# Pacing of the x loads in quarters on the sync queue, and a single-step swap of the group statistics

A Trainium2 kernel in raw Bass, reviewed for correctness before it was run.

## The reference

~~~python
import numpy as np
import jax
import jax.numpy as jnp
def _softmax(x, axis=-1):
    return jax.nn.softmax(x, axis=axis)
def _gelu(x):
    return jax.nn.gelu(x, approximate=True)
def _silu(x):
    return jax.nn.silu(x)
def _sigmoid(x):
    return jax.nn.sigmoid(x)
def _layernorm(x, axis=-1, eps=1e-05):
    m = jnp.mean(x, axis=axis, keepdims=True)
    v = jnp.var(x, axis=axis, keepdims=True)
    return (x - m) / jnp.sqrt(v + eps)
def _scatter_add(tgt, idx, src, axis=0):
    return tgt.at[idx].add(src)
def _segment_sum(src, seg, n):
    return jax.ops.segment_sum(src, seg, n)
kernel_name = 'mk_conv_preact_d1_conv_nchw256_r4_735293'
def setup_inputs(seed: int=0):
    np.random.seed(seed)
    _w = jnp.asarray
    def _rec_inputs():
        import jax
        import jax.numpy as jnp
        _gk = jax.random.key(seed)
        x = -0.0002091 + 1 * jax.random.normal(jax.random.fold_in(_gk, 1), (32, 64, 56, 56), jnp.float32)
        return x
    x = _rec_inputs()
    def _L0_conv_setup():
        import jax, jax.numpy as jnp
        import numpy as np
        B, CIN, COUT, H, W, K, KH, KW = (32, 64, 64, 56, 56, 4, 3, 3)
        STRIDE, PAD = ((1, 1), [(1, 1), (1, 1)])
        key = jax.random.key(seed)
        ks = jax.random.split(key, 8)
        s_w = 1.0 / np.sqrt(CIN * KH * KW)
        return {'x': jax.random.normal(ks[0], (B, CIN, H, W), jnp.float32), 'weight': jax.random.normal(ks[1], (K, COUT, CIN, KH, KW), jnp.float32) * s_w, 'bias': jax.random.normal(ks[2], (K, COUT), jnp.float32) * s_w, 'fc1_w': jax.random.normal(ks[3], (K, CIN), jnp.float32) / np.sqrt(CIN), 'fc1_b': jax.random.normal(ks[4], (K,), jnp.float32) * 0.01, 'fc2_w': jax.random.normal(ks[5], (K, K), jnp.float32) / np.sqrt(K), 'fc2_b': jax.random.normal(ks[6], (K,), jnp.float32) * 0.01}
    _L0_conv_all = _L0_conv_setup()
    _L0_conv_in = {k: v for k, v in _L0_conv_all.items() if k in ('weight', 'bias', 'fc1_w', 'fc1_b', 'fc2_w', 'fc2_b')}
    del _L0_conv_all
    return {'x': x, 'L0_conv_weight': _L0_conv_in['weight'], 'L0_conv_bias': _L0_conv_in['bias'], 'L0_conv_fc1_w': _L0_conv_in['fc1_w'], 'L0_conv_fc1_b': _L0_conv_in['fc1_b'], 'L0_conv_fc2_w': _L0_conv_in['fc2_w'], 'L0_conv_fc2_b': _L0_conv_in['fc2_b']}
def reference(x, L0_conv_weight, L0_conv_bias, L0_conv_fc1_w, L0_conv_fc1_b, L0_conv_fc2_w, L0_conv_fc2_b):
    import jax
    import jax.numpy as jnp
    def _L0_conv_ref(x, weight, bias, fc1_w, fc1_b, fc2_w, fc2_b):
        import jax, jax.numpy as jnp
        import numpy as np
        B, CIN, COUT, H, W, K, KH, KW = (32, 64, 64, 56, 56, 4, 3, 3)
        STRIDE, PAD = ((1, 1), [(1, 1), (1, 1)])
        pooled = x.mean(axis=(2, 3))
        a = jax.nn.relu(jnp.einsum('bc,kc->bk', pooled, fc1_w) + fc1_b)
        att = jax.nn.softmax(jnp.einsum('bk,jk->bj', a, fc2_w) + fc2_b, axis=1)
        agg_w = jnp.einsum('bk,koihw->boihw', att, weight)
        agg_b = att @ bias
        def conv_one(xi, wi):
            return jax.lax.conv_general_dilated(xi[None], wi, window_strides=STRIDE, padding=PAD, dimension_numbers=('NCHW', 'OIHW', 'NCHW'))[0]
        out = jax.vmap(conv_one)(x, agg_w)
        return out + agg_b[:, :, None, None]
    def _gn(v, G=32, eps=1e-05):
        B_, C_, H_, W_ = v.shape
        g = v.reshape(B_, G, C_ // G, H_, W_)
        m = jnp.mean(g, axis=(2, 3, 4), keepdims=True)
        s = jnp.var(g, axis=(2, 3, 4), keepdims=True)
        return ((g - m) / jnp.sqrt(s + eps)).reshape(v.shape)
    def _ln_c(v, eps=1e-06):
        m = jnp.mean(v, axis=1, keepdims=True)
        s = jnp.var(v, axis=1, keepdims=True)
        return (v - m) / jnp.sqrt(s + eps)
    def _ln_t(v, eps=1e-05):
        m = jnp.mean(v, axis=-1, keepdims=True)
        s = jnp.var(v, axis=-1, keepdims=True)
        return (v - m) / jnp.sqrt(s + eps)
    def _to_tokens(v):
        B_, C_, H_, W_ = v.shape
        return v.reshape(B_, C_, H_ * W_).transpose(0, 2, 1)
    def _from_tokens(t, like):
        B_, C_, H_, W_ = like.shape
        return t.transpose(0, 2, 1).reshape(B_, C_, H_, W_)
    x = x + _L0_conv_ref(_gn(x), L0_conv_weight, L0_conv_bias, L0_conv_fc1_w, L0_conv_fc1_b, L0_conv_fc2_w, L0_conv_fc2_b)
    return x
_drawn_inputs = setup_inputs
def setup_inputs(seed=0):
    import zlib
    import numpy as np
    out = dict(_drawn_inputs(seed))
    spreads = {}
    factors = {'L0_conv_bias': 3.014,
     'L0_conv_fc1_w': 8.0,
     'L0_conv_fc1_b': 8.0,
     'L0_conv_fc2_w': 8.0,
     'L0_conv_fc2_b': 8.0}
    for name, (base, spread) in spreads.items():
        noise = np.random.default_rng([zlib.crc32(name.encode()), seed]).standard_normal(out[name].shape)
        drawn = base * np.exp(spread * noise) if base else spread * noise
        out[name] = jnp.asarray(drawn.astype(out[name].dtype))
    for name, factor in factors.items():
        out[name] = (out[name] * factor).astype(out[name].dtype)
    return out
~~~

## The kernel before

This version passed the check below.

Parts that the change does not touch are left out, as marked.

~~~python
import concourse.bass as bass
from concourse import mybir
from concourse.alu_op_type import AluOpType as ALU
from contextlib import ExitStack
B, C, H, W, K, TAPS = 32, 64, 56, 56, 4, 9
PAIRS = B // 2
P = 2 * C
PIX = H * W
CENTRE = 4
REGION = H // 2
ROWS = 7
GROUPS = REGION // ROWS
GN = ROWS * W
HALF = REGION * W
SLOTS = 3
SPLIT = HALF + 2 * GN + W
LAST_ROWS = (8, 8, 7, 5)
TAP_ORDERS = ((4, 3, 5, 0, 1, 2, 6, 7, 8), (4, 3, 5, 6, 7, 8, 0, 1, 2))
CHUNK = 448
CHUNKS = PIX // CHUNK
PIECES = ((0, 2), (2, 4), (4, 6), (6, 7))
PIECE_OF = (0, 0, 1, 1, 2, 2, 3)
GATE = 1
XSCALE = 512.0
WLIMIT = 32768.0
EPS = 1e-5
ROOT_BITS = float(0x5F3759DF)
DOWN = 2.0 ** -40
FC1, BIAS, B1, FC2 = 0, K, 2 * K, 3 * K
SMALL = FC2 + K * (K + 1)
ONE, RANGE, WEIGHTS = K, K + 1, K + 2
SUMS = K + 2
TURNED = (2, 3, 0, 1)
X_RING = 4
WARM_PRODUCTS = (38, 8, 10, 5, 5, 4, 3)
EARLY = 4
GROUPED = 8
SUMS_AT = ((1, 2, 6), (1, 2, 2), (1, 2, 2), (1, 1, 8), (1, 0, 8), (1, 0, 1), (0, 2, 6), (0, 2, 4), (1, 0, 2))
SUMS_LATER = (1, 0, TAPS)
LED = 7
PART_ORDER = ((0, 0), (0, 1), (1, 0), (1, 1), (0, 2), (1, 2), (2, 0), (2, 1), (2, 2))
PARTS = tuple(slice(3 * row * C, 3 * (row + 1) * C) for row in (1, 0, 2))
def band(p, g, r):
    rows = LAST_ROWS if p == PAIRS - 1 else GROUPS * (ROWS,)
    at = sum(rows[:g])
    if r == 0:
        row = rows[-1] + at if g < GROUPS - 1 else 0
    else:
        row = REGION + at
    return row, rows[g], at * W
def mixed(p):
    return len(PARTS) * min(p + 1, EARLY) + (1 + p + 1 - EARLY if p >= EARLY else 0)
def mixtures(p):
    return len(PARTS) * min(p + 1, EARLY) + max(0, p + 1 - EARLY)
def shares(p, n=0):
    return n * K - max(0, n - 2) if p == 0 else K * (mixtures(p - 1) + n) - 1
def lows(p):
    return p + len(PARTS)
def dynamic_conv(nc, x, w_t, small, out):
    fp32, fp16 = mybir.dt.float32, mybir.dt.float16
    ACT, AX = mybir.ActivationFunctionType, mybir.AxisListType
    x_d = x.rearrange("(p i) c h w -> p (i c) (h w)", i=2)
    out_d = out.rearrange("(p i) c h w -> p (i c) (h w)", i=2)
    ctx = ExitStack()
    with ctx:
        def sb(name, shape, dt=fp32):
            return ctx.enter_context(nc.sbuf_tensor(name, shape, dt))
        def ps(name):
            return ctx.enter_context(nc.psum_tensor(name, [P, 512], fp32))
        def sem(name):
            return ctx.enter_context(nc.semaphore(name))
        x_sb = [sb(f"x{i}", [P, PIX]) for i in range(X_RING)]
        xh = [sb(f"xh{i}", [P, PIX], fp16) for i in range(2)]
        xl = [sb(f"xl{i}", [P, PIX], fp16) for i in range(2)]
        o_sb = [[sb(f"o{i}{r}", [P, HALF]) for r in range(2)] for i in range(2)]
        w_sb = sb("w_sb", [P, K, TAPS * C])
        mix = sb("mix", [P, TAPS * C])
# ... lines 78 to 88 left out
        wbound = sb("wbound", [P, 1])
        stats = sb("stats", [P, 2, CHUNKS * 6])
        own = sb("own", [P, 2])
        mv = sb("mv", [P, 2])
        guess = sb("guess", [P, 1])
        vhalf = sb("vhalf", [P, 1])
        square = sb("square", [P, 1])
        part_guess = sb("part_guess", [P, 1])
        series = sb("series", [P, 1])
        diff = sb("diff", [P, 1])
        newton = sb("newton", [P, 1])
        better = sb("better", [P, 1])
        rstd = sb("rstd", [P, 1])
        fdiff = sb("fdiff", [P, K])
        sums = sb("sums", [P, SUMS])
        prod = sb("prod", [P, K, K + 1])
        logit = sb("logit", [P, K])
        nmax = sb("nmax", [P, 1])
        ex = sb("ex", [P, K])
        exsum = sb("exsum", [P, 1])
        stdx = sb("stdx", [P, 1])
        rsum = sb("rsum", [P, 1])
        wrange = sb("wrange", [P, 1])
        bprod = sb("bprod", [P, K])
        bsum = sb("bsum", [P, 1])
        gm = [sb(f"gm{i}", [P, 1]) for i in range(2)]
        std = [sb(f"std{i}", [P, 1]) for i in range(2)]
        xsc = [sb(f"xsc{i}", [P, 1]) for i in range(2)]
        xof = [sb(f"xof{i}", [P, 1]) for i in range(2)]
        wsc = [sb(f"wsc{i}", [P, 1]) for i in range(2)]
        par = [sb(f"par{i}", [P, 2]) for i in range(2)]
        crossed = [sb(f"crossed{i}", [P, 2]) for i in range(2)]
        acc = [[ps(f"acc{t}{r}") for r in range(2)] for t in range(SLOTS)]
        tiny = [ps(f"tiny{m}") for m in range(2)]
        s_small = sem("s_small")
        s_weights = [sem(f"s_weights{n}") for n in range(2)]
        s_range = sem("s_range")
        s_std = sem("s_std")
        s_rstd = sem("s_rstd")
        s_const = sem("s_const")
        s_warm = sem("s_warm")
        s_wsquares = sem("s_wsquares")
        s_wnorms = sem("s_wnorms")
        x_piece = [sem(f"x_piece{n}") for n in range(len(PIECES))]
        x_in = [sem(f"x_in{i}") for i in range(X_RING)]
        dch = sem("dch")
        gch = sem("gch")
        s_chunk = sem("s_chunk")
        s_eps = sem("s_eps")
        s_most = sem("s_most")
        s_stats = sem("s_stats")
        s_other = sem("s_other")
        s_sums = sem("s_sums")
        s_norm = sem("s_norm")
        s_fc1 = sem("s_fc1")
        s_bound = sem("s_bound")
        s_logit = sem("s_logit")
        s_wsc = sem("s_wsc")
        s_exp = sem("s_exp")
        s_part = sem("s_part")
        s_share = sem("s_share")
        s_bias = sem("s_bias")
        s_mix = sem("s_mix")
        s_wh = sem("s_wh")
        s_wl = sem("s_wl")
        s_xn = [sem(f"s_xn{half}") for half in range(2)]
        s_xh = [sem(f"s_xh{half}") for half in range(2)]
        s_quarter = [sem(f"s_quarter{n}") for n in range(4)]
        s_strip = sem("s_strip")
        s_scaled = sem("s_scaled")
        s_xl = [sem(f"s_xl{half}") for half in range(2)]
        s_xl_first = sem("s_xl_first")
        s_par = sem("s_par")
        s_outp = [sem(f"s_outp{i}") for i in range(2)]
        s_conv = sem("s_conv")
        s_res = sem("s_res")
        s_res_last = sem("s_res_last")
        stored = [[sem(f"stored{i}{r}") for r in range(2)] for i in range(2)]
        def rows_of(t, half):
            return t[:, half * HALF:(half + 1) * HALF]
        halves = (slice(0, C), slice(C, P))
        last_pair = PAIRS - 1
        def high_inputs_made(engine, p, half):
            if p < EARLY:
                for n in (2 * half, 2 * half + 1):
                    engine.wait_ge(s_quarter[n], p + 1)
            else:
                engine.wait_ge(s_xh[half], p - EARLY + 1)
        def upper_rows(p, g):
            row, rows, at = band(p, g, 0)
            return out_d[p][:, row * W:(row + rows) * W], o_sb[p % 2][0][:, at:at + rows * W]
        def lower_rows(p, m, g):
            row, rows, at = band(p, g, 1)
            return out_d[p][halves[m], row * W:(row + rows) * W], o_sb[p % 2][1][halves[1 - m], at:at + rows * W]
        block = ctx.enter_context(nc.Block())
        @block.sync
        def _(sp):
            def first_load(p, half):
                pixels = slice(half * HALF, (half + 1) * HALF)
                sp.dma_start(x_sb[p][:, pixels], x_d[p, :, pixels]).then_inc(x_in[p], 16)
            def load_quarter(p, n):
                for half in range(2):
                    sp.wait_ge(s_xl[half], p - X_RING + 1)
                pixels = slice(n * HALF // 2, (n + 1) * HALF // 2)
                sp.dma_start(x_sb[p % X_RING][:, pixels], x_d[p, :, pixels]).then_inc(x_in[p % X_RING], 16)
            def cross_params(p):
                i = p % 2
                sp.wait_ge(s_par, p + 1)
                for m in range(2):
                    sp.dma_start(crossed[i][halves[1 - m], :], par[i][halves[m], :]).then_inc(s_outp[i], 16)
            def store_group(p, g):
                i, n = p % 2, GROUPS * p + g
                sp.wait_ge(s_res, 2 * n + 1)
                sp.dma_start(*upper_rows(p, g)).then_inc(stored[i][0], 16)
                sp.wait_ge(s_res, 2 * n + 2)
                for m in range(2):
                    sp.dma_start(*lower_rows(p, m, g)).then_inc(stored[i][1], 16)
            for n, (first, end) in enumerate(PIECES):
                pixels = slice(first * CHUNK, end * CHUNK)
                sp.dma_start(x_sb[0][:, pixels], x_d[0, :, pixels]).then_inc(x_piece[n], 16)
            sp.wait_ge(x_piece[GATE], 16)
            for n, ks in enumerate((slice(0, 2), slice(2, K))):
                sp.dma_start(w_sb[:, ks, :], w_t[:, ks, :]).then_inc(s_weights[n], 16)
            sp.wait_ge(s_weights[0], 16)
            for p in range(1, X_RING):
                for half in range(2):
                    first_load(p, half)
            cross_params(0)
            for p in range(PAIRS):
                for g in range(GROUPS if p < last_pair else GROUPS - 1):
                    store_group(p, g)
                    if g == 2 and p < last_pair:
                        cross_params(p + 1)
                    if p + X_RING < PAIRS:
                        load_quarter(p + X_RING, g)
            i, g = last_pair % 2, GROUPS - 1
            sp.wait_ge(s_res, 2 * GROUPS * PAIRS - 1)
            sp.dma_start(*upper_rows(last_pair, g)).then_inc(stored[i][0], 16)
            sp.wait_ge(s_res_last, 1)
            sp.dma_start(*lower_rows(last_pair, 0, g)).then_inc(stored[i][1], 16)
            for i in range(2):
                for r in range(2):
                    sp.wait_ge(stored[i][r], 16 * (1 + r) * GROUPS * PAIRS // 2)
        @block.gpsimd
        def _(pool):
            nc.gpsimd.memset(ones[:], 1.0)
            nc.gpsimd.memset(half_power[:], 0.5)
            nc.gpsimd.memset(scale[:], 1.0 / DOWN / WLIMIT)
            nc.gpsimd.memset(sums[:], 1.0 / C)
            nc.gpsimd.memset(eye[:], 0.0).then_inc(s_const, 1)
            pool.wait_ge(s_const, 1)
            nc.gpsimd.affine_select(out=eye[:], in_=eye[:], compare_op=ALU.not_equal, fill=1.0, base=0,
                                    pattern=[[-1, C]], channel_multiplier=1).then_inc(s_const, 1)
            pool.wait_ge(s_const, 2)
            nc.gpsimd.affine_select(out=eye[:], in_=eye[:], compare_op=ALU.not_equal, fill=1.0, base=-C,
                                    pattern=[[-1, C]], channel_multiplier=1).then_inc(s_const, 1)
            pool.wait_ge(s_small, 16)
            nc.gpsimd.tensor_scalar(b1_part[:], small_sb[:, B1:B1 + K], 1.0 / C, None,
                                    ALU.mult).then_inc(s_const, 1)
            pool.wait_ge(s_const, 4)
            def second_low_inputs(p):
                pool.wait_ge(s_xn[1], p + 1)
                high_inputs_made(pool, p, 1)
                pool.wait_ge(s_xl[0], p + 1)
                if p >= 2:
                    pool.wait_ge(s_conv, 2 * GROUPS * (p - 1))
                i = p % 2
                for start, end, done in ((HALF, SPLIT, s_xl_first), (SPLIT, PIX, s_xl[1])):
                    nc.gpsimd.tensor_tensor(xl[i][:, start:end], x_sb[p][:, start:end], xh[i][:, start:end],
                                            ALU.subtract).then_inc(done, 1)
            pool.wait_ge(s_wsquares, 1)
            nc.gpsimd.tensor_tensor(wnorms[:], wsquares[:], half_power[:], ALU.pow).then_inc(s_wnorms, 1)
            for p in range(EARLY):
                second_low_inputs(p)
        @block.vector
        def _(dve):
            LINKS = 5
            def link(n, ins):
                ins.then_inc(dch, 1)
                dve.wait_ge(dch, n)
            swap = [n ^ 1 for n in range(32)]
            def swap_stats(p, first, end):
                columns = slice(6 * first, 6 * end)
                return nc.vector.stream_shuffle(stats[:, 1, columns], stats[:, 0, columns], swap)
            def chunk_stats(p, start=0, end=CHUNKS):
                for t in range(start, end):
                    if p == 0:
                        dve.wait_ge(x_piece[PIECE_OF[t]], 16)
                    elif t == start:
                        dve.wait_ge(x_in[p % X_RING], 64 * (p // X_RING) + 32 * (p % X_RING != 0))
                    if p >= 1 and t == 0:
                        dve.wait_ge(s_norm, p)
                    if p == 0 and t == CHUNKS - 1:
                        dve.wait_ge(s_most, 1)
                        dve.wait_ge(s_eps, 1)
                        swap_stats(0, 0, CHUNKS - 1).then_inc(s_other, 1)
                    ins = nc.vector.bn_stats(stats[:, 0, 6 * t:6 * t + 6], x_sb[p % X_RING][:, t * CHUNK:(t + 1) * CHUNK])
                    if t == 0:
                        ins.then_inc(s_chunk, 1)
                    elif t == 2:
                        dve.wait_ge(s_chunk, p + 1)
                        nc.vector.tensor_scalar(stats[:, 0, 2:3], stats[:, 0, 2:3], EPS * PIX, None,
                                                ALU.add).then_inc(s_eps, 1)
                    elif p == 0 and t == CHUNKS - 2:
                        ins.then_inc(s_most, 1)
                if end == CHUNKS:
                    ins.then_inc(s_stats, 1)
            def swap_last_stats(p):
                dve.wait_ge(s_stats, p + 1)
                if p >= 1:
                    dve.wait_ge(s_eps, p + 1)
                swap_stats(p, CHUNKS - 1 if p == 0 else 0, CHUNKS).then_inc(s_other, 1)
            def group_stats(p):
                tt, ts, stt = nc.vector.tensor_tensor, nc.vector.tensor_scalar, nc.vector.scalar_tensor_tensor
                n, i = 8 * p, p % 2
                def glink(n, ins):
                    ins.then_inc(gch, 1)
                    dve.wait_ge(gch, n)
                nc.vector.bn_aggr(own[:], stats[:, 0, :]).then_inc(gch, 1)
                dve.wait_ge(s_other, p + 2)
                glink(n + 2, nc.vector.bn_aggr(mv[:], stats[:].rearrange("p a b -> p (a b)")))
                var = mv[:, 1:2]
                ts(guess[:].bitcast(mybir.dt.int32), var.bitcast(mybir.dt.int32), -0.5, ROOT_BITS, ALU.mult,
                   ALU.add).then_inc(gch, 1)
                ts(vhalf[:], var, -0.5, None, ALU.mult)
                tt(diff[:], own[:, 0:1], mv[:, 0:1], ALU.subtract).then_inc(gch, 1)
                dve.wait_ge(gch, n + 4)
                stt(out=square[:], in0=guess[:], scalar=guess[:], in1=var, op0=ALU.mult, op1=ALU.mult).then_inc(gch, 1)
                ts(part_guess[:], guess[:], 0.375, None, ALU.mult)
                dve.wait_ge(gch, n + 5)
                stt(out=series[:], in0=square[:], scalar=-10.0 / 3.0, in1=square[:], op0=ALU.add,
                    op1=ALU.mult).then_inc(gch, 1)
                if p >= 2:
                    for half in range(2):
                        dve.wait_ge(s_xn[half], p - 1)
                ts(gm[i][:], mv[:, 0:1], 1.0, None, ALU.mult)
                dve.wait_ge(gch, n + 6)
                stt(out=better[:], in0=series[:], scalar=5.0, in1=part_guess[:], op0=ALU.add,
                    op1=ALU.mult).then_inc(gch, 1)
                if p == 0:
                    dve.wait_ge(s_const, 4)
                    dve.wait_ge(s_small, 16)
                ts(fdiff[:], small_sb[:, FC1:FC1 + K], diff[:], None, ALU.mult)
                dve.wait_ge(gch, n + 7)
                glink(n + 8, stt(out=newton[:], in0=better[:], scalar=better[:], in1=vhalf[:], op0=ALU.mult, op1=ALU.mult))
                stt(out=rstd[:], in0=newton[:], scalar=1.5, in1=better[:], op0=ALU.add, op1=ALU.mult).then_inc(s_rstd, 1)
                dve.wait_ge(s_rstd, p + 1)
                if p >= 1:
                    dve.wait_ge(s_fc1, 2 * p)
                deviation = dict(in0=var, scalar=1.0 / WLIMIT, in1=rstd[:], op0=ALU.mult, op1=ALU.mult)
                if p >= 1:
                    stt(out=std[i][:], **deviation).then_inc(s_std, 1)
                stt(out=sums[:, 0:K], in0=fdiff[:], scalar=rstd[:], in1=b1_part[:], op0=ALU.mult, op1=ALU.add)
                if p == 0:
                    stt(out=sums[:, RANGE:RANGE + 1], **deviation).then_inc(s_sums, 1)
                else:
                    dve.wait_ge(s_std, p)
                    dve.wait_ge(s_bound, 1)
                    tt(sums[:, RANGE:RANGE + 1], std[i][:], wbound[:], ALU.add).then_inc(s_sums, 1)
                ts(xsc[i][:], rstd[:], XSCALE, None, ALU.mult)
                ts(xof[i][:], mv[:, 0:1], -XSCALE, rstd[:], ALU.mult, ALU.mult).then_inc(s_norm, 1)
                if p == 0:
                    stt(out=std[0][:], **deviation)
                if 1 <= p < PAIRS - 1:
                    chunk_stats(p + 1, 0, 1)
            def logits(p):
# ... lines 355 to 362 left out
            def scale_step(p, k):
                n, i = LINKS * p, p % 2
                if k == 0:
                    nc.vector.tensor_reduce(exsum[:], ex[:], AX.X, ALU.add).then_inc(dch, 1)
                elif k == 1:
                    dve.wait_ge(dch, n + 3)
                    nc.vector.scalar_tensor_tensor(out=stdx[:], in0=std[i][:], scalar=WLIMIT, in1=exsum[:],
                                                   op0=ALU.mult, op1=ALU.mult).then_inc(dch, 1)
                    total = tiny[i][:, RANGE:RANGE + 1]
                    if p == 0:
                        dve.wait_ge(s_range, 1)
                        nc.vector.scalar_tensor_tensor(
                            out=wrange[:], in0=tiny[1][:, WEIGHTS:WEIGHTS + 1], scalar=total, in1=exsum[:],
                            op0=ALU.add, op1=ALU.mult).then_inc(dch, 1)
                    else:
                        nc.vector.tensor_scalar(wrange[:], total, exsum[:], None, ALU.mult).then_inc(dch, 1)
                elif k == 2:
                    dve.wait_ge(dch, n + 5)
                    nc.vector.reciprocal(wsc[i][:], wrange[:]).then_inc(s_wsc, 1)
            def share(p, k, part, done):
                columns = dict(out=mix[:, part], in0=w_sb[:, k, part])
                if done > shares(p):
                    dve.wait_ge(s_part, done)
                if k == 0:
                    ins = nc.vector.tensor_scalar(**columns, scalar1=ex[:, 0:1], scalar2=None, op0=ALU.mult)
                else:
                    ins = nc.vector.scalar_tensor_tensor(**columns, scalar=ex[:, k:k + 1], in1=mix[:, part],
                                                         op0=ALU.mult, op1=ALU.add)
                ins.then_inc(s_part, 1)
            def add_residual():
                centre = mix[:, CENTRE * C:(CENTRE + 1) * C]
                nc.vector.scalar_tensor_tensor(out=centre, in0=eye[:], scalar=stdx[:], in1=centre,
                                               op0=ALU.mult, op1=ALU.add).then_inc(s_mix, 1)
            def mixture(p):
# ... lines 397 to 399 left out
                for k in range(K):
                    share(p, k, slice(0, TAPS * C), done + k)
                    scale_step(p, k)
                    params_step(p, k)
                dve.wait_ge(s_part, done + K)
                add_residual()
            def last_quarter(p):
                i = p % 2
                dve.wait_ge(s_norm, p + 1)
                if p >= 2:
                    dve.wait_ge(s_conv, 2 * GROUPS * (p - 1))
                pixels = slice(3 * HALF // 2, PIX)
                nc.vector.tensor_scalar(xh[i][:, pixels], x_sb[p][:, pixels], xsc[i][:], xof[i][:], ALU.mult,
                                        ALU.add).then_inc(s_quarter[3], 1)
            def first_mixture():
# ... lines 415 to 439 left out
            def mixture_in_parts(p):
                dve.wait_ge(s_exp, p + 1)
                dve.wait_ge(s_wh, mixed(p - 1))
                for n, part in enumerate(PARTS):
# ... lines 444 to 446 left out
                    for k in range(K):
                        share(p, k, part, done + k)
                        if n == 0:
                            scale_step(p, k)
                        elif n == 1:
                            params_step(p, k)
                    if n == 0:
# ... lines 454 to 471 left out
            def low_inputs(p, half):
# ... lines 473 to 475 left out
                if p >= 2:
                    dve.wait_ge(s_conv, 2 * GROUPS * (p - 1))
                nc.vector.tensor_tensor(rows_of(xl[i], half), rows_of(x_sb[p % X_RING], half),
                                        rows_of(xh[i], half), ALU.subtract).then_inc(s_xl[half], 1)
            def normalise(p, half):
                high_inputs_made(dve, p, half)
                i = p % 2
                v = rows_of(x_sb[p % X_RING], half)
                nc.vector.tensor_scalar(v, v, xsc[i][:], xof[i][:], ALU.mult, ALU.add).then_inc(s_xn[half], 1)
            def params_step(p, k):
                n, i = LINKS * p, p % 2
                if k == 0:
# ... lines 488 to 490 left out
                    if p == 0:
                        nc.vector.tensor_scalar(par[0][:, 0:1], tiny[1][:, WEIGHTS:WEIGHTS + 1], total, 1.0 / XSCALE,
                                                ALU.add, ALU.mult)
                    else:
                        nc.vector.tensor_scalar(par[i][:, 0:1], total, 1.0 / XSCALE, None, ALU.mult)
                    nc.vector.tensor_tensor(bprod[:], ex[:], small_sb[:, BIAS:BIAS + K], ALU.mult).then_inc(s_bias, 1)
                elif k == 1:
                    nc.vector.reciprocal(rsum[:], exsum[:])
                    dve.wait_ge(s_bias, 2 * p + 1)
                    nc.vector.tensor_reduce(bsum[:], bprod[:], AX.X, ALU.add).then_inc(s_bias, 1)
                elif k == 2:
                    dve.wait_ge(s_bias, 2 * p + 2)
                    nc.vector.tensor_scalar(par[i][:, 1:2], bsum[:], rsum[:], gm[i][:], ALU.mult,
                                            ALU.add).then_inc(s_par, 1)
            def normalise_first_quarter():
                dve.wait_ge(s_quarter[0], 1)
                v = x_sb[0][:, 0:HALF // 2]
                nc.vector.tensor_scalar(v, v, xsc[0][:], xof[0][:], ALU.mult, ALU.add).then_inc(s_scaled, 1)
            nc.vector.memset(warm[:], 0.0).then_inc(s_warm, 1)
# ... lines 510 to 517 left out
            low_inputs(0, 0)
            chunk_stats(1, 1, CHUNKS)
            swap_last_stats(1)
            group_stats(1)
            for p in range(1, EARLY):
# ... lines 523 to 526 left out
                low_inputs(p, 0)
                chunk_stats(p + 1, 1, CHUNKS)
                swap_last_stats(p + 1)
                group_stats(p + 1)
            for p in range(EARLY, PAIRS):
                logits(p)
                if p + 1 < PAIRS:
                    chunk_stats(p + 1, 1, 2)
                mixture(p)
                if p + 1 < PAIRS:
                    chunk_stats(p + 1, 2, 5)
                low_weights(p)
                if p <= LED:
                    normalise(p, 0)
                if p + 1 < PAIRS:
                    chunk_stats(p + 1, 5, CHUNKS)
                low_inputs(p, 0)
                low_inputs(p, 1)
                if p + 1 < PAIRS:
                    swap_last_stats(p + 1)
                    group_stats(p + 1)
            i, n = last_pair % 2, GROUPS * PAIRS - 1
            dve.wait_ge(s_outp[i], 32 * (last_pair // 2 + 1))
            dve.wait_ge(s_conv, 2 * n + 2)
            _, rows, at = band(last_pair, GROUPS - 1, 1)
            nc.vector.tensor_scalar(o_sb[i][1][:, at:HALF], acc[n % SLOTS][1][:, 0:rows * W], crossed[i][:, 0:1],
                                    crossed[i][:, 1:2], ALU.mult, ALU.add).then_inc(s_res_last, 1)
        @block.scalar
        def _(act):
            def normalise(p, half):
                i = p % 2
                act.wait_ge(s_xh[half], p - EARLY + 1)
                v = rows_of(x_sb[p % X_RING], half)
                nc.scalar.activation(v, v, ACT.Identity, bias=xof[i][:], scale=xsc[i][:]).then_inc(s_xn[half], 1)
            def normalise_quarter(p, n):
                i = p % 2
                act.wait_ge(s_quarter[n], p + 1)
                v = x_sb[p][:, n * HALF // 2:(n + 1) * HALF // 2]
                ins = nc.scalar.activation(v, v, ACT.Identity, bias=xof[i][:], scale=xsc[i][:])
                if n % 2 == 1:
                    ins.then_inc(s_xn[n // 2], 1)
            def high_quarter(p, n):
                i = p % 2
                act.wait_ge(s_norm, p + 1)
                if p >= 2:
                    act.wait_ge(s_conv, 2 * GROUPS * (p - 1))
                pixels = slice(n * HALF // 2, (n + 1) * HALF // 2)
                nc.scalar.activation(xh[i][:, pixels], x_sb[p][:, pixels], ACT.Identity,
                                     bias=xof[i][:], scale=xsc[i][:]).then_inc(s_quarter[n], 1)
            def first_high(first, end, done):
                act.wait_ge(s_norm, 1)
                pixels = slice(first * GN, end * GN)
                nc.scalar.activation(xh[0][:, pixels], x_sb[0][:, pixels], ACT.Identity,
                                     bias=xof[0][:], scale=xsc[0][:]).then_inc(done, 1)
            def high_from_x(p, half):
                i = p % 2
                act.wait_ge(s_norm, p + 1)
                if p >= 2:
                    act.wait_ge(s_conv, 2 * GROUPS * (p - 1))
                nc.scalar.activation(rows_of(xh[i], half), rows_of(x_sb[p % X_RING], half), ACT.Identity,
                                     bias=xof[i][:], scale=xsc[i][:]).then_inc(s_xh[half], 1)
            def high_weights(p):
# ... lines 589 to 593 left out
                high, mixed_w = (t.rearrange("p (r n) -> p r n", r=3) for t in (wh[i], mix))
                for rows in (slice(1, 2), slice(0, 3, 2)) if p == EARLY else (slice(0, 3),):
                    nc.scalar.activation(high[:, rows], mixed_w[:, rows], ACT.Copy, scale=wsc[i][:]).then_inc(s_wh, 1)
            def high_weights_part(p, n):
                i = p % 2
                if n == 0:
# ... lines 600 to 603 left out
                    if p >= 2:
                        act.wait_ge(s_conv, 2 * GROUPS * (p - 1))
                else:
                    act.wait_ge(s_part, shares(p, n + 1))
                part = PARTS[n]
# ... lines 609 to 620 left out
            def results(p, g, regions=range(2)):
                i, n = p % 2, GROUPS * p + g
                for r in regions:
                    if g == 0:
                        if r == 0:
                            act.wait_ge(s_par, p + 1)
                        else:
                            act.wait_ge(s_outp[i], 32 * (p // 2 + 1))
                        if p == 0:
# ... lines 630 to 679 left out
            normalise(4, 1)
            for p in range(4, PAIRS):
                if p > LED:
                    results(p - 1, 3)
                if p + 1 < PAIRS:
                    if p < LED:
                        high_from_x(p + 1, 0)
# ... lines 687 to 693 left out
                        normalise(p + 1, 1)
                    else:
                        high_from_x(p + 1, 0)
                        exponentials(p + 1)
# ... lines 698 to 703 left out
                        results(p, 2)
                else:
                    for g in range(GROUPS - 1):
                        results(p, g)
# ... lines 708 to 711 left out
        def _(pe):
# ... lines 713 to 727 left out
            def products(p, g, weights, inputs, steps=range(TAPS), start=False, stop=False):
                i, n = p % 2, GROUPS * p + g
                for step in steps:
                    for r in range(2):
                        for m in range(2):
                            tap = TAP_ORDERS[r if g == GROUPS - 1 else 0][step]
                            kh, kw = tap // 3, tap % 3
                            row, rows, _ = band(p, g, r)
                            r0 = row + kh - 1
                            top, bottom = max(0, -r0), min(rows, H - r0)
                            left, right = max(0, 1 - kw), min(W, W + 1 - kw)
                            pixels = acc[n % SLOTS][r][halves[m ^ r], 0:rows * W].rearrange("p (r c) -> p r c", c=W)
                            window = inputs[i].rearrange("p (r c) -> p r c", c=W)[
                                halves[m], r0 + top:r0 + bottom, left + kw - 1:right + kw - 1]
                            ins = nc.tensor.matmul(pixels[:, top:bottom, left:right],
                                                   weights[i][halves[m], tap * C:(tap + 1) * C], window,
                                                   start=start and step == 0, stop=stop and step == TAPS - 1)
                        if stop and step == TAPS - 1:
                            ins.then_inc(s_conv, 1)
            def high(p, g, steps=range(TAPS)):
                products(p, g, wh, xh, steps, start=True)
            def low(p, g, kind):
                weights, inputs = (wl, wh)[kind], (xh, xl)[kind]
                at = SUMS_AT[p] if p < len(SUMS_AT) else SUMS_LATER
                if at[:2] == (kind, g) and p + 1 < PAIRS:
                    products(p, g, weights, inputs, range(at[2]), stop=kind == 1)
                    image_sums(p + 1)
                    products(p, g, weights, inputs, range(at[2], TAPS), stop=kind == 1)
                else:
                    products(p, g, weights, inputs, stop=kind == 1)
            def slot_free(p, g):
# ... lines 759 to 775 left out
            for n in range(len(PARTS)):
                steps = range(3 * n, 3 * n + 3)
                pe.wait_ge(s_wh, n + 1)
                for g in range(SLOTS):
                    if (n, g) == (0, 0):
                        pe.wait_ge(s_strip, 2)
                    elif (n, g) == (0, 1):
                        pe.wait_ge(s_quarter[1], 1)
                        pe.wait_ge(s_quarter[2], 1)
                    elif (n, g) == (0, 2):
                        pe.wait_ge(s_quarter[3], 1)
                    elif (n, g) == (1, 0):
                        pe.wait_ge(s_quarter[0], 1)
                    high(0, g, steps)
                pe.wait_ge(s_wl, n + 1)
                for g in range(SLOTS):
                    products(0, g, wl, xh, steps)
            for p in range(GROUPED):
                for n, g in PART_ORDER if 1 <= p < EARLY else ():
                    if n == 0:
                        slot_free(p, g)
                    if g == 0:
                        pe.wait_ge(s_wh, mixed(p - 1) + n + 1)
                    if (n, g) == (0, 0):
                        pe.wait_ge(s_quarter[0], p + 1)
                        pe.wait_ge(s_quarter[2], p + 1)
                    elif (n, g) == (0, 1):
                        pe.wait_ge(s_quarter[1], p + 1)
                    elif (n, g) == (0, 2):
# ... lines 805 to 818 left out
                if p >= 1:
                    pe.wait_ge(s_wl, lows(p))
                    for g in range(SLOTS):
                        low(p, g, 0)
                pe.wait_ge(s_xl[0], p + 1)
                pe.wait_ge(*((s_xl_first, p + 1) if p < EARLY else (s_xl[1], p + 1)))
                for g in range(SLOTS):
                    if g == 2:
                        pe.wait_ge(s_xl[1], p + 1)
                    low(p, g, 1)
                g = GROUPS - 1
# ... lines 830 to 837 left out
            for first in range(0, GROUPS, 2):
# ... lines 839 to 843 left out
                for g in (first, first + 1):
                    for half in range(2):
                        pe.wait_ge(s_xl[half], p + 1)
                    low(p, g, 1)
            for p in range(GROUPED + 1, PAIRS):
# ... lines 849 to 851 left out
                for g in range(GROUPS):
# ... lines 853 to 857 left out
                    if g == 0:
                        for half in range(2):
                            pe.wait_ge(s_xl[half], p + 1)
                    low(p, g, 1)
def kernel(x, L0_conv_weight, L0_conv_bias, L0_conv_fc1_w, L0_conv_fc1_b, L0_conv_fc2_w, L0_conv_fc2_b):
# ... lines 863 to 870 left out
    arrays = {
        "x": np.ascontiguousarray(x),
        "w_t": np.concatenate([w, w[:, turned]], axis=0),
        "small": np.ascontiguousarray(np.concatenate([
            np.tile(np.asarray(L0_conv_fc1_w).T, (2, 1)),
            np.concatenate([bias, bias[:, turned]], axis=0),
            np.tile(np.asarray(L0_conv_fc1_b)[None], (P, 1)),
            np.concatenate([np.tile(rows.reshape(1, K * (K + 1)), (C, 1)) for rows in (fc2, fc2[turned])], axis=0),
# ... lines 879 to 881 left out
    ins = [nc.dram_tensor(n, a.shape, mybir.dt.from_np(a.dtype), kind="ExternalInput").ap()
           for n, a in arrays.items()]
    out = nc.dram_tensor("out", (B, C, H, W), mybir.dt.float32, kind="ExternalOutput").ap()
# ... lines 885 to 888 left out
~~~

## The change

The change spreads the loads of x so that they do not crowd the DMA engines while parameters and stores need them. Every pair after the first is now loaded in four quarters. The sync engine holds back some of the new quarters until one issued two earlier has landed, and for the early pairs most of the refill moves behind the pair's last store. The statistics of pair 0 also lose their early partial swap, so each pair does one stream_shuffle and `s_other` counts one per pair.

~~~diff
--- before.py
+++ after.py
@@ -134,9 +134,8 @@
         dch = sem("dch")
         gch = sem("gch")
         s_chunk = sem("s_chunk")
         s_eps = sem("s_eps")
-        s_most = sem("s_most")
         s_stats = sem("s_stats")
         s_other = sem("s_other")
         s_sums = sem("s_sums")
         s_norm = sem("s_norm")
@@ -182,16 +181,16 @@
             return out_d[p][halves[m], row * W:(row + rows) * W], o_sb[p % 2][1][halves[1 - m], at:at + rows * W]
         block = ctx.enter_context(nc.Block())
         @block.sync
         def _(sp):
-            def first_load(p, half):
-                pixels = slice(half * HALF, (half + 1) * HALF)
-                sp.dma_start(x_sb[p][:, pixels], x_d[p, :, pixels]).then_inc(x_in[p], 16)
             def load_quarter(p, n):
-                for half in range(2):
-                    sp.wait_ge(s_xl[half], p - X_RING + 1)
+                if p >= X_RING:
+                    for half in range(2):
+                        sp.wait_ge(s_xl[half], p - X_RING + 1)
                 pixels = slice(n * HALF // 2, (n + 1) * HALF // 2)
                 sp.dma_start(x_sb[p % X_RING][:, pixels], x_d[p, :, pixels]).then_inc(x_in[p % X_RING], 16)
+            def quarter_landed(p, n):
+                sp.wait_ge(x_in[p % X_RING], 64 * (p // X_RING - (p % X_RING == 0)) + 16 * (n + 1))
             def cross_params(p):
                 i = p % 2
                 sp.wait_ge(s_par, p + 1)
                 for m in range(2):
@@ -209,19 +208,30 @@
             sp.wait_ge(x_piece[GATE], 16)
             for n, ks in enumerate((slice(0, 2), slice(2, K))):
                 sp.dma_start(w_sb[:, ks, :], w_t[:, ks, :]).then_inc(s_weights[n], 16)
             sp.wait_ge(s_weights[0], 16)
-            for p in range(1, X_RING):
-                for half in range(2):
-                    first_load(p, half)
+            for n in range(4):
+                load_quarter(1, n)
             cross_params(0)
+            for p in range(2, X_RING):
+                for n in range(4):
+                    if n >= 2:
+                        quarter_landed(p, n - 2)
+                    else:
+                        quarter_landed(p - 1, n + 2)
+                    load_quarter(p, n)
             for p in range(PAIRS):
                 for g in range(GROUPS if p < last_pair else GROUPS - 1):
                     store_group(p, g)
                     if g == 2 and p < last_pair:
                         cross_params(p + 1)
-                    if p + X_RING < PAIRS:
-                        load_quarter(p + X_RING, g)
+                    if p + X_RING < PAIRS and (p >= GROUPED or g == 2):
+                        load_quarter(p + X_RING, 0 if p < GROUPED else g)
+                if p < GROUPED:
+                    for n in range(1, 4):
+                        if n >= 2:
+                            quarter_landed(p + X_RING, n - 2)
+                        load_quarter(p + X_RING, n)
             i, g = last_pair % 2, GROUPS - 1
             sp.wait_ge(s_res, 2 * GROUPS * PAIRS - 1)
             sp.dma_start(*upper_rows(last_pair, g)).then_inc(stored[i][0], 16)
             sp.wait_ge(s_res_last, 1)
@@ -266,47 +276,37 @@
             def link(n, ins):
                 ins.then_inc(dch, 1)
                 dve.wait_ge(dch, n)
             swap = [n ^ 1 for n in range(32)]
-            def swap_stats(p, first, end):
-                columns = slice(6 * first, 6 * end)
-                return nc.vector.stream_shuffle(stats[:, 1, columns], stats[:, 0, columns], swap)
             def chunk_stats(p, start=0, end=CHUNKS):
                 for t in range(start, end):
                     if p == 0:
                         dve.wait_ge(x_piece[PIECE_OF[t]], 16)
                     elif t == start:
-                        dve.wait_ge(x_in[p % X_RING], 64 * (p // X_RING) + 32 * (p % X_RING != 0))
+                        dve.wait_ge(x_in[p % X_RING], 64 * (p // X_RING + (p % X_RING != 0)))
                     if p >= 1 and t == 0:
                         dve.wait_ge(s_norm, p)
-                    if p == 0 and t == CHUNKS - 1:
-                        dve.wait_ge(s_most, 1)
-                        dve.wait_ge(s_eps, 1)
-                        swap_stats(0, 0, CHUNKS - 1).then_inc(s_other, 1)
                     ins = nc.vector.bn_stats(stats[:, 0, 6 * t:6 * t + 6], x_sb[p % X_RING][:, t * CHUNK:(t + 1) * CHUNK])
                     if t == 0:
                         ins.then_inc(s_chunk, 1)
                     elif t == 2:
                         dve.wait_ge(s_chunk, p + 1)
                         nc.vector.tensor_scalar(stats[:, 0, 2:3], stats[:, 0, 2:3], EPS * PIX, None,
                                                 ALU.add).then_inc(s_eps, 1)
-                    elif p == 0 and t == CHUNKS - 2:
-                        ins.then_inc(s_most, 1)
                 if end == CHUNKS:
                     ins.then_inc(s_stats, 1)
             def swap_last_stats(p):
                 dve.wait_ge(s_stats, p + 1)
-                if p >= 1:
-                    dve.wait_ge(s_eps, p + 1)
-                swap_stats(p, CHUNKS - 1 if p == 0 else 0, CHUNKS).then_inc(s_other, 1)
+                dve.wait_ge(s_eps, p + 1)
+                nc.vector.stream_shuffle(stats[:, 1, :], stats[:, 0, :], swap).then_inc(s_other, 1)
             def group_stats(p):
                 tt, ts, stt = nc.vector.tensor_tensor, nc.vector.tensor_scalar, nc.vector.scalar_tensor_tensor
                 n, i = 8 * p, p % 2
                 def glink(n, ins):
                     ins.then_inc(gch, 1)
                     dve.wait_ge(gch, n)
                 nc.vector.bn_aggr(own[:], stats[:, 0, :]).then_inc(gch, 1)
-                dve.wait_ge(s_other, p + 2)
+                dve.wait_ge(s_other, p + 1)
                 glink(n + 2, nc.vector.bn_aggr(mv[:], stats[:].rearrange("p a b -> p (a b)")))
                 var = mv[:, 1:2]
                 ts(guess[:].bitcast(mybir.dt.int32), var.bitcast(mybir.dt.int32), -0.5, ROOT_BITS, ALU.mult,
                    ALU.add).then_inc(gch, 1)
~~~

## The check

The check is the build for the chip, then a run in the instruction-level simulator with its race detector on. The run must end, and the outputs must be finite and agree with the reference within bounds. The ways it can end:

A. it passes
B. a data race: two accesses to the same memory (SBUF, PSUM or DRAM) that nothing orders, a PSUM bank conflict among them
C. a semaphore race: a wait that different increments can meet, or an increment or clear that is not ordered with a wait and can change what the wait sees
D. deadlock or hang: instructions wait on each other for ever, whether the build finds the cycle, the simulator stops, or the run times out
E. NaN or inf turns up in an output or on the way
F. wrong values: finite, but they differ from the reference by more than the check allows
G. a read of memory that was never written or still holds another tile's data, or an access out of bounds
H. the build refuses the kernel: no space, an operand or instruction that the hardware rules do not allow, or a check of the builder such as low-precision accumulation
I. the chip stops the program with an error

## The review, before the run

**Totals on `x_in`.** Pair 0 uses `x_piece`, so `x_in[0]` starts with pair 4. Each later pair adds 4 × 16 = 64.
- The new wait `64 * (p // X_RING + (p % X_RING != 0))` gives 64 for p = 1, 2, 3 and 4, then 128 for p = 5 and 8. Each value is the full sum for that pair.
- The next loads into the same slot wait for both `s_xl[half]` at `p - X_RING + 1`. DVE reaches the `s_xl[0]` count after its own `x_in` wait. No later increment can therefore stand in for a missing quarter, and readers of `x_sb` see complete data.

**Base of `quarter_landed`.** `64 * (p // X_RING - (p % X_RING == 0))` is 0 for p = 1 to 4 and 64 for p = 5 to 8. Adding `16 * (n + 1)` is the intended count, and every value is reachable.

**Coverage.** For p < 8, quarter 0 of pair p + 4 goes out at g == 2 and quarters 1 to 3 follow the group loop. For p = 8 to 11, quarter g goes out at each g. Every quarter of pairs 4 to 15 is issued once. Quarters are 784 columns, and 4 × 784 = 3136 = PIX.

**Overwriting `x_sb`.** `load_quarter` still waits on both `s_xl` halves for p ≥ 4. The first loads of pairs 1 to 3 need no wait. Safe.

**Deadlock.** `cross_params(0)` now sits ahead of the loads of pairs 2 and 3.
- It needs `s_par` ≥ 1, which comes from pair 0's parameters. Pair 1's quarters are already issued, and DVE first touches pair 2 in `group_stats(1)`.
- Later, `store_group(p, 3)` stands before quarters 1 to 3 of pair p + 4. Results of pair p do not depend on pair p + 4, whose statistics begin in `group_stats(p + 3)`.
- No cycle found.

**Statistics.** `swap_last_stats` waits for `s_stats` and `s_eps` at p + 1, so both the last bn_stats and the EPS adjustment are complete. One shuffle covers all 42 columns, the shape already used for p ≥ 1. One increment per pair matches `dve.wait_ge(s_other, p + 1)`. `own` is read after the same waits. The visible uses of `s_most` are all removed. Numerics are unchanged.

**Least trusted: the partial counts in `quarter_landed`.** All four quarters of a pair add to one semaphore, and the sync engine now waits on values between the totals.
- Take p = 2. Quarters 0 and 1 are issued with 16 each on `x_in[2]`, and nothing orders one completion against the other. At n = 2, `quarter_landed(2, 0)` waits for 16 while both are in flight.
- Either quarter can supply that 16, or a mixture of engine increments from both. At n = 3 the wait for 32 has quarters 0, 1 and 2 as candidates.
- The refill has the same shape. For p = 0, quarters 0 and 1 of pair 4 are outstanding on `x_in[0]` when `quarter_landed(p + X_RING, n - 2)` asks for 16.

Sharing the sync queue does not settle this. The Trainium skill's "DMA: Bandwidth & Descriptors" page says completion is not FIFO per issuing engine. It also says that when in-flight DMAs share a semaphore, a wait for an earlier count may be met by the later DMA's increments, and it asks for one semaphore per in-flight slot.

The values computed would survive, because the waits only pace the queue and `chunk_stats` waits for the full 64. A detector that requires each wait to be met by one definite set of increments would still object.

The visible older code avoids this form. `x_piece` and `s_weights` have one semaphore per transfer, and `s_outp` is awaited only at 32 per pair of transfers. The older `x_in` waits were also full totals. The remaining route to a pass is a detector that treats transfers of one queue as completing in order.

Chances: A 0.32, B 0.02, C 0.60, D 0.02, E 0.01, F 0.01, G 0.01, H 0.01, I 0.00.

Forecast: C

## The result

The version failed with a semaphore race.

~~~text
SemaphoreRace: SP (I-68) waits for semaphore $115 x_in1 >= 48, which can be met by SP (I-60) (incremented it to 16), SP (I-61) (incremented it to 32), SP (I-62) (incremented it to 48) and also by SP (I-61) (incremented it to 32), SP (I-62) (incremented it to 48), SP (I-63) (incremented it to 64): on hardware the wait may pass after either.
~~~

## The repair

A later version passed the same check. Against the failing version:

~~~diff
--- before.py
+++ after.py
@@ -124,19 +124,19 @@
         s_weights = [sem(f"s_weights{n}") for n in range(2)]
         s_range = sem("s_range")
         s_std = sem("s_std")
         s_rstd = sem("s_rstd")
         s_const = sem("s_const")
         s_warm = sem("s_warm")
         s_wsquares = sem("s_wsquares")
         s_wnorms = sem("s_wnorms")
         x_piece = [sem(f"x_piece{n}") for n in range(len(PIECES))]
-        x_in = [sem(f"x_in{i}") for i in range(X_RING)]
+        x_in = [[sem(f"x_in{i}{n}") for n in range(2)] for i in range(X_RING)]
         dch = sem("dch")
         gch = sem("gch")
         s_chunk = sem("s_chunk")
         s_eps = sem("s_eps")
         s_stats = sem("s_stats")
         s_other = sem("s_other")
         s_sums = sem("s_sums")
         s_norm = sem("s_norm")
         s_fc1 = sem("s_fc1")
@@ -181,21 +181,21 @@
             return out_d[p][halves[m], row * W:(row + rows) * W], o_sb[p % 2][1][halves[1 - m], at:at + rows * W]
         block = ctx.enter_context(nc.Block())
         @block.sync
         def _(sp):
             def load_quarter(p, n):
                 if p >= X_RING:
                     for half in range(2):
                         sp.wait_ge(s_xl[half], p - X_RING + 1)
                 pixels = slice(n * HALF // 2, (n + 1) * HALF // 2)
-                sp.dma_start(x_sb[p % X_RING][:, pixels], x_d[p, :, pixels]).then_inc(x_in[p % X_RING], 16)
+                sp.dma_start(x_sb[p % X_RING][:, pixels], x_d[p, :, pixels]).then_inc(x_in[p % X_RING][n % 2], 16)
             def quarter_landed(p, n):
-                sp.wait_ge(x_in[p % X_RING], 64 * (p // X_RING - (p % X_RING == 0)) + 16 * (n + 1))
+                sp.wait_ge(x_in[p % X_RING][n % 2], 32 * (p // X_RING - (p % X_RING == 0)) + 16 * (n // 2 + 1))
             def cross_params(p):
                 i = p % 2
                 sp.wait_ge(s_par, p + 1)
                 for m in range(2):
                     sp.dma_start(crossed[i][halves[1 - m], :], par[i][halves[m], :]).then_inc(s_outp[i], 16)
             def store_group(p, g):
                 i, n = p % 2, GROUPS * p + g
                 sp.wait_ge(s_res, 2 * n + 1)
                 sp.dma_start(*upper_rows(p, g)).then_inc(stored[i][0], 16)
@@ -276,19 +276,20 @@
             def link(n, ins):
                 ins.then_inc(dch, 1)
                 dve.wait_ge(dch, n)
             swap = [n ^ 1 for n in range(32)]
             def chunk_stats(p, start=0, end=CHUNKS):
                 for t in range(start, end):
                     if p == 0:
                         dve.wait_ge(x_piece[PIECE_OF[t]], 16)
                     elif t == start:
-                        dve.wait_ge(x_in[p % X_RING], 64 * (p // X_RING + (p % X_RING != 0)))
+                        for n in range(2):
+                            dve.wait_ge(x_in[p % X_RING][n], 32 * (p // X_RING + (p % X_RING != 0)))
                     if p >= 1 and t == 0:
                         dve.wait_ge(s_norm, p)
                     ins = nc.vector.bn_stats(stats[:, 0, 6 * t:6 * t + 6], x_sb[p % X_RING][:, t * CHUNK:(t + 1) * CHUNK])
                     if t == 0:
                         ins.then_inc(s_chunk, 1)
                     elif t == 2:
                         dve.wait_ge(s_chunk, p + 1)
                         nc.vector.tensor_scalar(stats[:, 0, 2:3], stats[:, 0, 2:3], EPS * PIX, None,
                                                 ALU.add).then_inc(s_eps, 1)
~~~

## Why

**The fault.** All four quarters of a pair add to one semaphore:

`sp.dma_start(x_sb[p % X_RING][:, pixels], x_d[p, :, pixels]).then_inc(x_in[p % X_RING], 16)`

The new pacing helper then waits for a value between the totals:

`sp.wait_ge(x_in[p % X_RING], 64 * (p // X_RING - (p % X_RING == 0)) + 16 * (n + 1))`

**How the message arises.** In code order, the sync engine issues the four quarters of pair 1 with no wait on `x_in[1]` between them. It then runs `cross_params(0)` and enters the loop over `range(2, X_RING)`.

The first trip is p = 2, n = 0, which calls `quarter_landed(p - 1, n + 2)`, that is `quarter_landed(1, 2)`. Its value is 64 × (0 − 0) + 16 × 3 = 48 on `x_in[1]`.

Four transfers of 16 each are outstanding, and 48 is three of them. The message lists two such sets: I-60, I-61, I-62 and I-61, I-62, I-63. These fit the four quarters of pair 1 in issue order. The author's line means "quarter 2 has landed", but the count cannot say which three contributed.

By reading, the same shape comes again. `quarter_landed(2, 0)` asks for 16 with quarters 0 and 1 outstanding, and the refill of pairs 4 to 11 does likewise after the group loop. The run stopped at the first case, so these later ones were not run.

The version before waited on `x_in` only at full totals (32 more for a pair loaded in two halves, 64 more for a pair loaded in four quarters). No wait there depended on which transfer came first.

**The repair.** Each slot gets two semaphores, and quarter n uses `x_in[p % X_RING][n % 2]`. The helper waits for `32 * (p // X_RING - (p % X_RING == 0)) + 16 * (n // 2 + 1)`.
- `quarter_landed(1, 2)` now asks for 32 on `x_in[1][0]`. Of the transfers issued by then, only quarters 0 and 2 of pair 1 add to it, so 32 is the total. `quarter_landed(1, 3)` is the same on `x_in[1][1]`.
- `quarter_landed(2, 0)` asks for 16 on `x_in[2][0]`. Quarter 2, the other contributor, is issued only after that wait, so quarter 0 alone can meet it.
- `quarter_landed(2, 1)` is met by quarter 1 alone, since quarter 3 follows the wait.
- For pair 8 the wait is 32 + 16 = 48 on `x_in[0][0]`. The 32 from pair 4 is already complete, because the load waits for `s_xl`, which DVE raises after its own full wait.
- Quarters of pairs 12 to 15 may overlap in flight, but only DVE waits for them, at full totals.

This is a cure. Each wait on `x_in` now has one possible set of increments, and a `quarter_landed` wait means that the named quarter has landed. The new pair of waits in `chunk_stats` follows from the split: 32 per pair on each semaphore is again the full total.

**What has nothing to do with it.** The removal of `s_most`, the single shuffle in `swap_last_stats`, the new `s_other` count and the order of the loads all stay as they were, and the repaired version passes with them.

**What is not settled.** No run shows whether the split alone is the smallest repair. Dropping the partial waits would also remove the ambiguity, but it would lose the pacing (not run).

## On a chip

Little harm is likely: the ambiguous waits only pace when the sync engine issues more loads, and for every pair after the first DVE still waits for the pair's full 64 before it reads that pair in `x_sb`, so an early pass would loosen the pacing and leave the values alone. That rests on the code. That such a wait can pass early rests on the Trainium skill's page "DMA: Bandwidth & Descriptors", which says a count shared by DMAs in flight can be filled by a later DMA's early engine completions.

## The review in hindsight

The review was right. The deciding step was: "All four quarters of a pair add to one semaphore, and the sync engine now waits on values between the totals." It also saw that the values computed would survive and that the checker would still object.

Two small flaws remain. It worked out `quarter_landed(2, 0)`, while the first partial wait in code order is `quarter_landed(1, 2)`, at 48 with four quarters outstanding. Evaluating the `else` branch at p = 2, n = 0 would have given the very wait in the message.

"Either quarter can supply that 16" describes the checker's view, but is too strong for the chip. Both transfers span 128 partitions and so use the same 16 DMA engines, and the skill's DMA page says each engine's semaphore write lands after its earlier writes. A full set from the later quarter would imply the earlier one. The mixture of engine increments, which the review named next, is the case that holds.

## What to carry to other kernels

When a change adds a wait at a value below the total of the transfers already issued on a semaphore, list every transfer in flight that adds to it. If more than one set of them can reach the value, the checker reports a semaphore race, even when the transfers share one queue and the wait only paces the issue. Give transfers that can be in flight together separate semaphores, or wait at full totals and check that no later transfer on the semaphore can be issued before the wait has passed. Where two semaphores alternate, check for each wait whether the next transfer on that semaphore is issued after it, or whether the wait stands at the total of all that has been issued.
